# A change to a kernel

A Trainium2 kernel in raw Bass. Each change is traced through the code before it is run; then its result is given, and at the end why.

## The inputs

From the reference program:

~~~python
kernel_name = 'mk_flamingo_gated_d2_seqx_r4_5f97be'
~~~

The reference program's inputs, by name, type and shape:

~~~text
x: float32 [1, 2048, 256]
ctx_2048: float32 [1, 1601, 512]
mask_BxS2_if0: int32 [1, 1601]
g_xattn: float32 [2]
g_ffn: float32 [2]
L0_xattn_W_in: float32 [256, 256]
L0_xattn_b_in: float32 [256]
L0_xattn_g_res: float32 [256]
L0_xattn_g_init: float32 [512]
L0_ffn_base_w: float32 [256, 256]
L0_ffn_base_b: float32 [256]
L0_ffn_lora_A: float32 [256, 8]
L0_ffn_lora_B: float32 [8, 8, 256]
L0_ffn_router_w: float32 [8, 256]
L0_ffn_router_b: float32 [8]
L1_xattn_w_qkv: float32 [768, 256]
L1_xattn_w_proj: float32 [256, 256]
L1_xattn_b_proj: float32 [256]
L1_ffn_expert_weights: float32 [2048, 2]
L1_ffn_expert_indices: int32 [2048, 2]
L1_ffn_w1_A: float32 [512, 256]
L1_ffn_w1_B: float32 [512, 1024]
L1_ffn_w2_A: float32 [512, 1024]
L1_ffn_w2_B: float32 [512, 256]
~~~

## The kernel

This version passes the check below. Parts that the changes do not touch are left out, as marked.

~~~python
import math
from contextlib import ExitStack
import numpy as np
import concourse.bass as bass
from concourse import mybir
F32 = mybir.dt.float32
BF16 = mybir.dt.bfloat16
I32 = mybir.dt.int32
U32 = mybir.dt.uint32
ALU = mybir.AluOpType
ACT = mybir.ActivationFunctionType
AX = mybir.AxisListType.X
P = 128
T, C = 2048, 256
CC = C // P
NT = T // P
U = 4
NC = 1601
CT = -(-NC // P)
TAIL = NC - (CT - 1) * P
HEADS, D = 16, 16
G = 4
NG = HEADS // G
QB = 512
NQ = T // QB
KEYS = T + NC
KT = NT + CT
KPAD = KT * P
# ... lines 29 to 36 stand in the diff
NP = E // 2
R8 = 8
# ... lines 39 to 46 stand in the diff
    return P if kt < KT - 1 else TAIL
def build(nc, a, out):
# ... lines 49 to 56 stand in the diff
        def sb(name, shape, dtype=F32, stack=ctx):
            return stack.enter_context(nc.sbuf_tensor(name, shape, dtype))
        def sem(name):
            return ctx.enter_context(nc.semaphore(name))
        sc_ps = [ctx.enter_context(nc.psum_tensor(f"sc_ps{i}", [P, 2, 512], F32)) for i in range(2)]
        pv_ps = ctx.enter_context(nc.psum_tensor("pv_ps", [P, 512], F32))
        mx_ps = [ctx.enter_context(nc.psum_tensor(f"mx_ps{i}", [P, 512], F32)) for i in range(3)]
        tr_ps = mx_ps[2]
# ... lines 65 to 71 stand in the diff
        gates = sb("gates", [P, 4])
        gates_in = sb("gates_in", [P, 4])
        bn = sb("bn", [P, U, 6])
        mv = sb("mv", [P, NT, 2])
        lnv = sb("lnv", [P, NT])
        lns = sb("lns", [P, NT])
        rstd = sb("rstd", [P, NT])
# ... lines 79 to 81 left out
        tmp = [sb(f"tmp{u}", [P, C]) for u in range(U)]
        mvu = sb("mvu", [P, U, 2])
        xnew = [sb(f"xnew{u}", [P, C]) for u in range(U)]
        w_pr = sb("w_pr", [P, CC, C])
        b_pr = sb("b_pr", [P, C])
        attn = sb("attn", [P, NT, C])
# ... lines 88 to 101 stand in the diff
        for n in "abce":
            for s in ("xs_ready", "xT_mm", "hT_ready", "out_mm"):
                ph[n, s] = sem(f"{n}_{s}")
        lg_ready, ex_ready, m64_ready, m64_tr, m64_ev, lora_mm = (sem(n) for n in (
            "lg_ready", "ex_ready", "m64_ready", "m64_tr", "m64_ev", "lora_mm"))
        c_p0, c_r1, c_p1, c_p2, qk_out = (sem(n) for n in ("c_p0", "c_r1", "c_p1", "c_p2", "qk_out"))
        km_in = [sem(f"km_in{c}") for c in range(NCH)]
        kx_in = [sem(f"kx_in{c}") for c in range(NCH)]
        q_in = [sem(f"q_in{i}") for i in range(NQ)]
# ... lines 111 to 118 left out
        early = ExitStack()
        w_in = sb("w_in", [P, CC, C], F32, early)
        w_b0 = sb("w_b0", [P, CC, C + 2 * R8], F32, early)
        w_qkv = sb("w_qkv", [P, CC, 3 * C], F32, early)
        w_lb = sb("w_lb", [RK, C], F32, early)
        b_in, b_b0 = sb("b_in", [P, C], F32, early), sb("b_b0", [P, C], F32, early)
# ... lines 125 to 131 stand in the diff
        mask_i = sb("mask_i", [P, CT], I32, early)
        mask_f = sb("mask_f", [P, CT], F32, early)
        off = sb("off", [P, CT], F32, early)
        bidx = sb("bidx", [P, CT], F32, early)
        neg = sb("neg", [P, CT], F32, early)
        onesb = sb("onesb", [P, 1], BF16, early)
        bnd = sb("bnd", [P, NT], F32, early)
        off2 = sb("off2", [P, NT], F32, early)
        plug = sb("plug", [P, NT], F32, early)
        plug_i = sb("plug_i", [P, NT], U32, early)
        lg = [sb(f"lg{u}", [P, R8], F32, early) for u in range(U)]
        lmx = [sb(f"lmx{u}", [P, 1], F32, early) for u in range(U)]
        ex = [sb(f"ex{u}", [P, R8], F32, early) for u in range(U)]
        esum = [sb(f"esum{u}", [P, 1], F32, early) for u in range(U)]
        gate = [sb(f"gate{u}", [P, R8], BF16, early) for u in range(U)]
        m64 = [sb(f"m64{u}", [P, 2 * R8, R8], F32, early) for u in range(U)]
        m64T = [sb(f"m64T{u}", [RK, P], F32, early) for u in range(U)]
        later = ExitStack()
        PB = sb("PB", [P, 3, 4, T], BF16, later)
        CP = sb("CP", [P, 3, CC, CT * P], BF16, later)
        GB = sb("GB", [P, NT, C], F32, later)
        rest = [sb(f"rest{u}", [P, 4 * P], F32, later) for u in range(U)]
        later.close()
        iota = sb("iota", [P, T], F32, early)
        CK = sb("CK", [P, CT, C], F32, early)
        UU = sb("UU", [P, CT, C], F32, early)
        sb("to_PB_end", [P, 3 * 4 * T // 2 - T - 2 * CT * C], F32, early)
        HOT = sb("HOT", [P, CT, T], BF16, early)
# ... lines 160 to 164 left out
        QS = [sb(f"QS{i}", [P, G, QB], BF16, att) for i in range(NQ)]
        PX = [sb(f"PX{i}", [P, G, QB], F32, att) for i in range(PR)]
# ... lines 167 to 172 left out
        rcp = sb("rcp", [P, 4, G], F32, att)
# ... lines 174 to 183 left out
        XT = sb("XT", [P, CC, T], F32, moe)
        UT = sb("UT", [P, NP, QB], F32, moe)
        GE = [sb(f"GE{i}", [P, 2, QB], F32, moe) for i in range(2)]
        CB = sb("CB", [P, NP, QB], F32, moe)
        CB1 = sb("CB1", [P, QB], F32, moe)
        Z = sb("Z", [P, NP, QB], F32, moe)
# ... lines 190 to 203 left out
        for qb in range(NQ):
# ... lines 205 to 223 left out
        def wait_ring(pe, g, use):
            at = ring_at[use] - 3
            while at > -len(ring):
                before = ring[at]
                got = before and taken(g if at >= 0 else g - 1, before)
                if got:
                    pe.wait_ge(*got)
# ... lines 231 to 264 stand in the diff
            sp.wait_ge(pads_zero, 1)
# ... lines 266 to 293 stand in the diff
            load_q(0, 0)
            for c in range(NCH):
                load_k(KM, km_in, 0, c)
# ... lines 297 to 333 left out
            for k in range(2):
                sp.dma_start(idx[:, k, :], a["idx"][k:k + 1, :].to_broadcast([P, T])).then_inc(tok_in, 16)
                sp.dma_start(wts[:, k, :], a["wts"][k:k + 1, :].to_broadcast([P, T])).then_inc(tok_in, 16)
            with sp.Fori(0, NQ) as b:
                sp.wait_ge(y_done, b * 4 + 4 + Y0)
                sp.dma_start(out.rearrange("(j p) c -> p j c", p=P)[:, bass.ds(b * 4, 4), :],
                             X[:, bass.ds(b * 4, 4), :]).then_inc(y_out, 16)
# ... lines 341 to 363 stand in the diff
            pool.wait_ge(cv_in, 32)
            def copy_v(g, c):
                n = min(4, KT - 4 * c)
                r = P if 4 * c + n < KT else TAIL
                src = V[0:r, 4 * c:4 * c + n, bass.ds(g * G * D, G * D)].rearrange("p k (h d) -> p k h d", h=G)
# ... lines 369 to 375 left out
        @block.scalar
        def _(act):
# ... lines 378 to 385 stand in the diff
            act.dma_start(b_pr[:, :], a["b_pr"].to_broadcast([P, C])).then_inc(weights_in, 16)
            act.dma_start(b_rt[:, :], a["b_rt"].to_broadcast([P, R8])).then_inc(weights_in, 16)
            act.dma_start(g_ini[:, :], a["g_ini"].to_broadcast([P, C])).then_inc(weights_in, 16)
            act.dma_start(g_res[:, :], a["g_res"]).then_inc(weights_in, 16)
            act.dma_start(bn[:, 0, :], a["consts"][:, 0:6]).then_inc(weights_in, 16)
# ... lines 391 to 408 stand in the diff
                cols = slice(blk * QB, blk * QB + n)
                act.wait_ge(ck_tr, k + 1)
                act.activation(CP[:, 0, c, cols], tr_bank[k % 4][:, 0:n], ACT.Copy).then_inc(ck_p0, 1)
                act.wait_ge(ck_r1, k + 1)
                act.activation(CP[:, 1, c, cols], rest[k % 4][:, 0:n], ACT.Copy).then_inc(ck_p1, 1)
# ... lines 414 to 420 stand in the diff
                    ins.then_inc(ph["a", "hT_ready"], 1)
            run_slots(act, slot_a)
            def copy_hT(n, at):
                if at:
                    t, u = at
                    act.wait_ge(ph[n, "xT_mm"], t + 1)
# ... lines 427 to 441 stand in the diff
                if at := tile(i, u, 1):
                    t, w = at
                    act.wait_ge(ph["c", "out_mm"], t + 1)
                    act.activation(PB[:, 0, :, bass.ds(t * P, P)], out_bank[w].rearrange("p (k t) -> p k t", k=4), ACT.Copy).then_inc(c_p0, 1)
                if at := tile(i, u, 0):
                    t, w = at
                    act.wait_ge(c_r1, t + 1)
# ... lines 449 to 456 stand in the diff
                i = g * NQ + qb
                for kt in range(KT):
                    r = rows(kt)
                    for p in range(2):
# ... lines 461 to 463 left out
                        act.activation(PX[kt % PR][0:r, 2 * p:2 * p + 2, :], sc_ps[p][0:r, :, :], ACT.Exp,
                                       scale=D ** -0.5).then_inc(exp_done, 1)
# ... lines 466 to 472 stand in the diff
                act.activation(XT[:, :, bass.ds(b * QB + u * P, P)], mx_ps[u % 2][:, 0:C].rearrange("p (c t) -> p c t", c=CC),
                               ACT.Copy).then_inc(f_hT, 1)
            def token_block(b, last):
                for p in range(NP):
                    act.wait_ge(s1_mm, b * NP + p + 1)
# ... lines 478 to 485 left out
            with act.Fori(0, NQ - 1) as b:
                token_block(b, False)
            token_block(NQ - 1, True)
        @block.vector
# ... lines 490 to 499 stand in the diff
            def leave(n, per):
                assert cnt[0] == per, (cnt[0], per)
                fixed[0] += n * per
                base[0], cnt[0] = fixed[0], 0
# ... lines 504 to 510 stand in the diff
            v.wait_ge(cum_mm, 1)
            link(v.tensor_tensor_scan(off[:, :], ones[:, 0:CT], tr_bank[0][:, CT:2 * CT], 0.0, ALU.mult, ALU.add))
            link(v.tensor_tensor(out=off[:, :], in0=off[:, :], in1=tr_bank[0][:, CT:2 * CT], op=ALU.subtract))
# ... lines 514 to 523 stand in the diff
            link(v.tensor_scalar(crs[:, :], crs[:, :], u_scale, None, ALU.mult))
            v.wait_ge(weights_in, 16 * N_W)
# ... lines 526 to 538 stand in the diff
                cols = slice(blk * QB, blk * QB + n)
                v.wait_ge(ck_p0, k + 1)
# ... lines 541 to 554 stand in the diff
                link(v.reciprocal(rstd[:, :], lns[:, :]))
            def normalise(at, scale, done):
                if not at:
                    return
                t, u = at
                v.tensor_scalar(xs[u][:, :], X[:, t, :], mv[:, t, 0:1], scale[:, bass.ds(t, 1)],
                                ALU.subtract, ALU.mult).then_inc(done, 1)
# ... lines 562 to 569 stand in the diff
            v.tensor_scalar(lnv[:, :], rstd2[:, :], 1.0, 1e-5, ALU.mult, ALU.add).then_inc(sqrt_in, 1)
            v.wait_ge(sqrt_out, 3)
# ... lines 572 to 611 stand in the diff
                if at := tile(i, u, 0):
                    t, w = at
                    v.wait_ge(c_p0, t + 1)
                    v.tensor_tensor(out=rest[w][:, :].rearrange("p (k t) -> p k t", k=4),
                                    in0=out_bank[w].rearrange("p (k t) -> p k t", k=4), in1=PB[:, 0, :, bass.ds(t * P, P)],
                                    op=ALU.subtract).then_inc(c_r1, 1)
                    link(v.tensor_copy(V[:, t, :], tr_bank[w][:, C:2 * C]))
                    v.wait_ge(c_p1, t + 1)
                    v.tensor_tensor(out=PB[:, 2, :, bass.ds(t * P, P)], in0=rest[w][:, :].rearrange("p (k t) -> p k t", k=4),
# ... lines 621 to 628 stand in the diff
                        continue
                    c, q = divmod(n, 4 * G)
                    v.wait_ge(mx_mm, (g * NQ + qb + ahead) * M_OPS + n + 1)
                    v.reduce_max(mp[:, q, c:c + 1], ring_bank(("m", qb, kt, k))[:, 0:width(c)], AX).then_inc(mx_red, 1)
# ... lines 633 to 643 left out
                v.tensor_copy(mrow[:, :], ring_bank(("turn", qb, TURN, 0))[0:3 * G, :]).then_inc(mrow_ready, 1)
# ... lines 645 to 719 left out
            leave(NQ - 1, 2 * NP)
            token_block(NQ - 1, True)
        @block.tensor
# ... lines 723 to 729 stand in the diff
            pe.wait_ge(pads_zero, 1)
            pe.wait_ge(hot_ready, CT)
            for t in range(NT):
                for j in range(CT):
                    r = P if j < CT - 1 else TAIL
                    ins = mm2(tr_bank[1][:, t:t + 1], HOT[0:r, j, t * P:(t + 1) * P], onesb[0:r, :], j == 0, j == CT - 1)
            ins.then_inc(cnt_mm, 1)
            pe.wait_ge(cum2_in, 1)
# ... lines 738 to 744 stand in the diff
                if j:
                    ins = mm2(out_bank[j % 4][:, 0:C], lmat1, UU[:, j - 1, :], False, True)
                ins.then_inc(dep_mm, 1)
            for k in range(2 * 4):
# ... lines 749 to 753 left out
                for jj in range(min(4, CT - 4 * blk)):
                    ins = pe.transpose(tr_bank[k % 4][:, jj * P:(jj + 1) * P], CK[:, 4 * blk + jj, c * P:(c + 1) * P], ident)
                ins.then_inc(ck_tr, 1)
            pe.wait_ge(ck_p2, 8)
            def turn(n, at):
                if at:
                    t, u = at
                    pe.wait_ge(ph[n, "xs_ready"], t + 1)
                    for c in range(CC):
                        ins = pe.transpose(tr_bank[u][:, c * P:(c + 1) * P], xs[u][:, c * P:(c + 1) * P], ident)
                    ins.then_inc(ph[n, "xT_mm"], 1)
            def project(n, at, w, stop=True):
                t, u = at
                pe.wait_ge(ph[n, "hT_ready"], t + 1)
                for c in range(CC):
                    ins = mm2(out_bank[u][:, 0:C], hT[u][:, c, :], w[:, c, 0:C], c == 0, stop and c == CC - 1)
# ... lines 770 to 777 stand in the diff
            run_slots(pe, linear_slot("a", w_in))
            def base_and_router(at):
                if at:
                    t, u = at
                    pe.wait_ge(ph["b", "hT_ready"], t + 1)
                    for c in range(CC):
# ... lines 784 to 797 stand in the diff
                if at := tile(i, u, 2):
                    t, w = at
                    pe.wait_ge(ph["c", "hT_ready"], t + 1)
                    for c in range(CC):
                        mm2(tr_bank[w][:, C:2 * C], hT[w][:, c, :], w_qkv[:, c, 2 * C:3 * C], c == 0, c == CC - 1)
                    for k in range(4):
                        for c in range(CC):
# ... lines 805 to 810 stand in the diff
            def maxima(g, qb, kt, part):
                for k, (ahead, n) in list(enumerate(m_ops(kt)))[part]:
                    if isinstance(g, int) and not 0 <= g * NQ + qb + ahead < NG * NQ:
                        continue
                    c, q = divmod(n, 4 * G)
# ... lines 816 to 824 stand in the diff
            def turn_maxima(g, qb):
                pe.wait_ge(mst_ready, g * NQ + qb + 2)
                use = ("turn", qb, TURN, 0)
                wait_ring(pe, g, use)
                for t in range(4):
                    ins = pe.matmul(ring_bank(use)[0:3 * G, t * P:(t + 1) * P], mst[:, t, :, :].rearrange("p r h -> p (r h)"), ident_b[:, :],
                                    start=True, stop=True)
                ins.then_inc(mrow_mm, 1)
            def scores(g, qb, kt, p):
# ... lines 834 to 840 stand in the diff
                                    start=True, stop=True)
                ins.then_inc(qk_mm, 1)
            def weigh(g, qb, kt):
# ... lines 844 to 848 left out
                for h in range(G):
                    ins = pe.matmul(pv_ps[32 * h:32 * h + 32, :], Vg[0:r, kt, h, :], PX[kt % PR][0:r, h, :],
# ... lines 851 to 952 left out
def constants():
    logp = np.float32(-1e-3)
    dt = np.float32(-np.log(-np.expm1(logp)))
    factor = np.float64(np.exp(-dt))
    c = np.zeros((P, C_ALL), np.float32)
    q, p = np.arange(P)[:, None], np.arange(P)[None, :]
    c[:, C_ID:C_ID + P] = q == p
    c[:, C_TRI:C_TRI + P] = q <= p
    c[:, C_ONE:C_ONE + P] = 1
# ... lines 962 to 968 stand in the diff
    from concourse import mybir as _mybir
    from concourse.bass_utils import run_bass_kernel_spmd as _run
    x = {k: np.asarray(v) for k, v in inputs.items()}
    mask = np.zeros((CT * P,), np.int32)
    mask[:NC] = x["mask_BxS2_if0"][0]
# ... lines 974 to 988 stand in the diff
    }
    nc = _bacc.Bacc("TRN2", target_bir_lowering=False, num_devices=1)
# ... lines 991 to 999 left out
~~~

## The check

Each version is built for the chip and then run in the instruction-level simulator with its race detector on. The run must end, and the outputs must be finite and agree with the reference within bounds. A version can fail by a data race, a semaphore race, a deadlock, NaN or inf, wrong values, a read of memory that it has not written, or a refusal by the build. The simulator fills memory that was never written with NaN and refuses most reads of bytes that still belong to an earlier tile.

## Change 1, to the kernel above

~~~diff
--- before.py
+++ after.py
@@ -29,8 +29,9 @@
 CH = 512
 NCH = -(-KEYS // CH)
 SLOTS = 6
-K_PART = (0, 1, 2, 0, 1, 0)
-Q_PART = (0, 0, 0, 1, 1, 2)
+K_RUNS = ((0, 3), (0, 2), (0, 1))
+Q_RUNS = ((0, 3), (1, 2), (2, 1))
+K_LOADS, Q_LOADS = len(K_RUNS), SLOTS
 SR = SLOTS * D
 E, RK, FF = 8, 64, 1024
 NF = FF // P
@@ -39,8 +40,7 @@
 LN_EPS = 1e-5
 PR = 3
 C_ID, C_TRI, C_ONE, C_L0, C_L1, C_EC = 0, P, 2 * P, 3 * P, 4 * P, 5 * P
-C_IOTA = C_EC + NP
-C_ALL = C_IOTA + T
+C_ALL = C_EC + NP
 def width(c):
     return min(CH, KEYS - c * CH)
 def rows(kt):
@@ -49,8 +49,8 @@
     logp = np.float32(-1e-3)
     dt = np.float32(-np.log(-np.expm1(logp)))
     u_scale = float(np.float32(dt * np.exp(logp)) / dt)
-    qd = nc.dram_tensor("q_stack", (HEADS, SR, T), BF16)
-    kd = nc.dram_tensor("k_stack", (HEADS, SR, KPAD), BF16)
+    qd = nc.dram_tensor("q_parts", (3 * D, HEADS, T), BF16)
+    kd = nc.dram_tensor("k_parts", (3 * D, HEADS, KPAD), BF16)
     depool = nc.dram_tensor("depool", (CT * P, C), F32)
     ctx = ExitStack()
     with ctx:
@@ -65,7 +65,7 @@
         out_bank = [sc_ps[0][:, 0, :], sc_ps[0][:, 1, :], sc_ps[1][:, 0, :], sc_ps[1][:, 1, :]]
         tr_bank = [pv_ps[:, :], mx_ps[0][:, :], mx_ps[1][:, :], tr_ps[:, :]]
         X = sb("X", [P, NT, C])
-        cst = sb("cst", [P, C_IOTA])
+        cst = sb("cst", [P, C_ALL])
         ident, tri, ones = cst[:, C_ID:C_ID + P], cst[:, C_TRI:C_TRI + P], cst[:, C_ONE:C_ONE + P]
         lmat0, lmat1 = cst[:, C_L0:C_L0 + P], cst[:, C_L1:C_L1 + P]
         ident_b = sb("ident_b", [P, P], BF16)
@@ -88,14 +88,13 @@
         values = ExitStack()
         V = sb("V", [P, KT, C], F32, values)
         consts_in, x_in, ck_in, cv_in, mask_in = (sem(n) for n in ("consts_in", "x_in", "ck_in", "cv_in", "mask_in"))
-        weights_in = sem("weights_in")
+        weights_in, late_w_in, iota_ready = sem("weights_in"), sem("late_w_in"), sem("iota_ready")
         pads_zero, dve, acte, idb_ready = sem("pads_zero"), sem("dve"), sem("acte"), sem("idb_ready")
         tanh_done, sq_done = sem("tanh_done"), sem("sq_done")
         sqrt_in, sqrt_out = sem("sqrt_in"), sem("sqrt_out")
         cum_in, cum_mm, hot_ready, cnt_mm, cum2_in, cum2_mm, plug_ready = (sem(n) for n in (
             "cum_in", "cum_mm", "hot_ready", "cnt_mm", "cum2_in", "cum2_mm", "plug_ready"))
-        u_ready, dep_mm, dep_ev, dep_out, gathered, gb_ready = (sem(n) for n in (
-            "u_ready", "dep_mm", "dep_ev", "dep_out", "gathered", "gb_ready"))
+        u_ready, dep_mm, dep_ev, dep_out, gathered = (sem(n) for n in ("u_ready", "dep_mm", "dep_ev", "dep_out", "gathered"))
         ck_tr, ck_p0, ck_r1, ck_p1, ck_p2 = (sem(n) for n in ("ck_tr", "ck_p0", "ck_r1", "ck_p1", "ck_p2"))
         ck_out = sem("ck_out")
         ph = {}
@@ -125,7 +124,9 @@
         b_rt = sb("b_rt", [P, R8], F32, early)
         g_ini = sb("g_ini", [P, C], F32, early)
         g_res = sb("g_res", [P, CC], F32, early)
-        ss = sb("ss", [P, CT, 2], F32, early)
+        ss = sb("ss", [P, CT], F32, early)
+        bnc = sb("bnc", [P, CT, 6], F32, early)
+        mvc = sb("mvc", [P, CT, 2], F32, early)
         crs = sb("crs", [P, CT], F32, early)
         crt = sb("crt", [P, CT], F32, early)
         sq_junk = sb("sq_junk", [P, C], F32, early)
@@ -231,34 +232,35 @@
                     return
                 at -= 3
         XT_AT = [6, 12, 18, 24]
-        N_W = 13
+        DEP_PIECES = [slice(0, 5), slice(5, 9), slice(9, CT)]
+        N_W = 11
         TOKB = [slice(4 * i, 4 * i + 4) for i in range(NQ)]
         BODIES = NT // U
+        LOOPED = BODIES - 2
         def tile(i, u, ahead):
             t = i * U + u + ahead
             if isinstance(i, int) and not 0 <= t < NT:
                 return None
             return t, (u + ahead) % U
         def run_slots(eng, slot, enter=None, leave=None, mark=None):
-            for i in (-1,):
-                for u in range(U):
-                    slot(i, u)
+            for u in range(-2, U):
+                slot(-1, u)
             if mark:
                 mark()
-            with eng.Fori(0, BODIES - 1) as i:
+            with eng.Fori(0, LOOPED) as i:
                 if enter:
                     enter(i)
                 for u in range(U):
                     slot(i, u)
             if leave:
                 leave()
-            for u in range(U):
-                slot(BODIES - 1, u)
+            for i in range(LOOPED, BODIES):
+                for u in range(U):
+                    slot(i, u)
         @block.sync
         def _(sp):
-            sp.dma_start(cst[:, :], a["consts"][:, 0:C_IOTA]).then_inc(consts_in, 16)
+            sp.dma_start(cst[:, :], a["consts"][:, :]).then_inc(consts_in, 16)
             sp.dma_start(mask_i[:, :], a["mask"]).then_inc(mask_in, 16)
-            sp.dma_start(iota[:, :], a["consts"][:, C_IOTA:C_ALL]).then_inc(consts_in, 16)
             full = (CT - 1) * P
             sp.dma_start(CK[:, 0:CT - 1, :], a["ctx"][0:full, 0:C].rearrange("(j p) c -> p j c", p=P)).then_inc(ck_in, 16)
             sp.dma_start(V[:, NT:KT - 1, :], a["ctx"][0:full, C:2 * C].rearrange("(j p) c -> p j c", p=P)).then_inc(cv_in, 16)
@@ -266,28 +268,37 @@
             sp.dma_start(CK[0:TAIL, CT - 1, :], a["ctx"][full:NC, 0:C]).then_inc(ck_in, 16)
             sp.dma_start(V[0:TAIL, KT - 1, :], a["ctx"][full:NC, C:2 * C]).then_inc(cv_in, 16)
             sp.dma_start(X[:, :, :], a["x"].rearrange("(j p) c -> p j c", p=P)).then_inc(x_in, 16)
-            sp.wait_ge(dep_ev, CT)
-            sp.dma_start(depool.rearrange("(j p) c -> p j c", p=P), UU[:, :, :]).then_inc(dep_out, 16)
+            sp.dma_start(w_qkv[:, :, :], a["w_qkv"].rearrange("(c p) n -> p c n", p=P)).then_inc(late_w_in, 16)
+            sp.dma_start(w_pr[:, :, :], a["w_pr"].rearrange("(c p) n -> p c n", p=P)).then_inc(late_w_in, 16)
+            for j in DEP_PIECES:
+                sp.wait_ge(dep_ev, j.stop)
+                sp.dma_start(depool.rearrange("(j p) c -> p j c", p=P)[:, j, :], UU[:, j, :]).then_inc(dep_out, 16)
             sp.wait_ge(ck_p2, 2 * 4)
-            for s in range(SLOTS):
-                for c in range(CC):
-                    sp.dma_start(kd[8 * c:8 * c + 8, D * s:D * s + D, T:KPAD], CP[:, K_PART[s], c, :]).then_inc(ck_out, 16)
+            for s in range(3):
+                sp.dma_start(kd[D * s:D * s + D].rearrange("(c d) h t -> (d h) c t", c=CC)[:, :, T:KPAD], CP[:, s, :, :]).then_inc(ck_out, 16)
             with sp.Fori(0, NT // U) as i:
                 sp.wait_ge(c_p2, i * U + U)
                 tok = bass.ds(i * QB, QB)
-                for s in range(SLOTS):
-                    for c in range(CC):
-                        sp.dma_start(kd[8 * c:8 * c + 8, D * s:D * s + D, tok], PB[:, K_PART[s], CC + c, tok]).then_inc(qk_out, 16)
-                        sp.dma_start(qd[8 * c:8 * c + 8, D * s:D * s + D, tok], PB[:, Q_PART[s], c, tok]).then_inc(qk_out, 16)
-            sp.wait_ge(ck_out, 16 * SLOTS * CC)
-            sp.wait_ge(qk_out, 16 * SLOTS * CC * 2 * (NT // U))
+                for s in range(3):
+                    sp.dma_start(kd[D * s:D * s + D].rearrange("(c d) h t -> (d h) c t", c=CC)[:, :, tok], PB[:, s, CC:2 * CC, tok]).then_inc(qk_out, 16)
+                    sp.dma_start(qd[D * s:D * s + D].rearrange("(c d) h t -> (d h) c t", c=CC)[:, :, tok], PB[:, s, 0:CC, tok]).then_inc(qk_out, 16)
+            sp.wait_ge(ck_out, 16 * 3)
+            sp.wait_ge(qk_out, 16 * 6 * BODIES)
             sp.wait_ge(c_p2, NT)
             def load_q(g, qb):
-                sp.dma_start(QS[qb][0:SR, :, :], qd[bass.ds(g * G, G), :, qb * QB:(qb + 1) * QB]
-                             .rearrange("h p q -> p h q")).then_inc(q_in[qb], 16)
+                at = 0
+                for part, n in Q_RUNS:
+                    for _ in range(n):
+                        src = qd[D * part:D * part + D, bass.ds(g * G, G), qb * QB:(qb + 1) * QB]
+                        sp.dma_start(QS[qb][at:at + D, :, :], src).then_inc(q_in[qb], 16)
+                        at += D
             def load_k(dst, done, g, c):
                 cols = slice(c * CH, c * CH + width(c))
-                sp.dma_start(dst[0:SR, :, cols], kd[bass.ds(g * G, G), :, cols].rearrange("h p k -> p h k")).then_inc(done[c], 16)
+                at = 0
+                for part, n in K_RUNS:
+                    src = kd[D * part:D * (part + n), bass.ds(g * G, G), cols]
+                    sp.dma_start(dst[at:at + n * D, :, cols], src).then_inc(done[c], 16)
+                    at += n * D
             def load_m(j):
                 sp.wait_ge(mrow_ready, j + 1)
                 sp.dma_start(QS[(j if isinstance(j, int) else 0) % NQ][SR:SR + 3, :, :], mrow[:, :]).then_inc(m_in, 16)
@@ -341,23 +352,20 @@
             sp.wait_ge(y_out, 16 * NQ)
         @block.gpsimd
         def _(pool):
+            pool.iota(iota[:, :], [[1, T]], 0, 0, allow_small_or_imprecise_dtypes=True).then_inc(iota_ready, 1)
             pool.memset(CK[:, CT - 1, :], 0.0)
             pool.memset(V[:, KT - 1, :], 0.0)
             for u in range(U):
                 pool.memset(m64[u][:, R8:2 * R8, :], 0.0)
             pool.memset(onesb[:, :], 1.0).then_inc(pads_zero, 1)
-            pool.wait_ge(dep_out, 16)
+            pool.wait_ge(dep_out, 16 * len(DEP_PIECES))
             pool.wait_ge(plug_ready, 1)
             for t in range(NT):
                 pool.indirect_dma_start(out=GB[:, t, :], out_offset=None, in_=depool[:, :],
                                         in_offset=bass.IndirectOffsetOnAxis(ap=plug_i[:, t:t + 1], axis=0)).then_inc(gathered, 16)
-            pool.wait_ge(gathered, 16 * NT)
-            pool.wait_ge(weights_in, 16 * N_W)
-            pool.tensor_tensor(out=GB[:, :, :], in0=GB[:, :, :], in1=b_in[:, :].unsqueeze(1).to_broadcast([P, NT, C]),
-                               op=ALU.add).then_inc(gb_ready, 1)
             pool.wait_ge(c_p2, NT)
-            pool.wait_ge(qk_out, 16 * SLOTS * CC * 2 * (NT // U))
-            pool.wait_ge(ck_out, 16 * SLOTS * CC)
+            pool.wait_ge(qk_out, 16 * 6 * BODIES)
+            pool.wait_ge(ck_out, 16 * 3)
             pool.memset(KX[SR:SR + 32, :, :], 1.0).then_inc(fill_done, 1)
             pool.wait_ge(fill_done, 1)
             pool.memset(Vg[:, :, :, D:2 * D], 1.0).then_inc(fill_done, 1)
@@ -378,8 +386,6 @@
             act.dma_start(gates_in[:, 0:4], a["gates"].to_broadcast([P, 4])).then_inc(weights_in, 16)
             act.dma_start(w_in[:, :, :], a["w_in"].rearrange("(c p) n -> p c n", p=P)).then_inc(weights_in, 16)
             act.dma_start(w_b0[:, :, :], a["w_b0"].rearrange("(c p) n -> p c n", p=P)).then_inc(weights_in, 16)
-            act.dma_start(w_qkv[:, :, :], a["w_qkv"].rearrange("(c p) n -> p c n", p=P)).then_inc(weights_in, 16)
-            act.dma_start(w_pr[:, :, :], a["w_pr"].rearrange("(c p) n -> p c n", p=P)).then_inc(weights_in, 16)
             act.dma_start(w_lb[:, :], a["w_lb"]).then_inc(weights_in, 16)
             act.dma_start(b_in[:, :], a["b_in"].to_broadcast([P, C])).then_inc(weights_in, 16)
             act.dma_start(b_b0[:, :], a["b_b0"].to_broadcast([P, C])).then_inc(weights_in, 16)
@@ -391,18 +397,13 @@
             act.wait_ge(weights_in, 16 * N_W)
             act.activation(gates[:, :], gates_in[:, :], ACT.Tanh).then_inc(tanh_done, 1)
             act.wait_ge(ck_in, 32)
-            act.wait_ge(cv_in, 32)
             for j in range(CT):
-                for h, src in enumerate((CK[:, j, :], V[:, NT + j, :])):
-                    act.activation(sq_junk[:, :], src, ACT.Square, accum_out=ss[:, j, h:h + 1]).then_inc(sq_done, 1)
-                    act.wait_ge(sq_done, 2 * j + h + 1)
+                act.activation(sq_junk[:, :], CK[:, j, :], ACT.Square, accum_out=ss[:, j:j + 1]).then_inc(sq_done, 1)
+                act.wait_ge(sq_done, j + 1)
             def sqrt(dst, src, n):
                 act.wait_ge(sqrt_in, n)
                 act.activation(dst, src, ACT.Sqrt).then_inc(sqrt_out, 1)
             sqrt(crt[:, :], crs[:, :], 1)
-            for j in range(CT):
-                act.wait_ge(dep_mm, min(j + 2, CT))
-                act.activation(UU[:, j, :], out_bank[j % 4][:, 0:C], ACT.Copy).then_inc(dep_ev, 1)
             for k in range(2 * 4):
                 blk, c = divmod(k, CC)
                 n = min(4, CT - 4 * blk) * P
@@ -414,7 +415,7 @@
             sqrt(lns[:, :], lnv[:, :], 2)
             sqrt(lns[:, :], lnv[:, :], 3)
             def slot_a(i, u):
-                if at := tile(i, u, 3):
+                if at := tile(i, u, 4):
                     act.wait_ge(ph["a", "xT_mm"], at[0] + 1)
                     for c in range(CC):
                         ins = act.activation(hT[at[1]][:, c, :], tr_bank[at[1]][:, c * P:(c + 1) * P], ACT.Copy, scale=g_res[:, c:c + 1])
@@ -427,15 +428,15 @@
                     act.activation(hT[u][:, :, :].rearrange("p c t -> p (c t)"), tr_bank[u][:, 0:C], ACT.Copy).then_inc(ph[n, "hT_ready"], 1)
             sqrt(lns[:, :], lnv[:, :], 4)
             def slot_b(i, u):
-                if at := tile(i, u, 2):
+                if at := tile(i, u, 3):
                     t, w = at
                     act.wait_ge(lg_ready, t + 1)
                     act.activation(ex[w][:, :], lg[w][:, :], ACT.Exp, accum_out=esum[w][:, :]).then_inc(ex_ready, 1)
-                if at := tile(i, u, 1):
+                if at := tile(i, u, 2):
                     t, w = at
                     act.wait_ge(m64_tr, t + 1)
                     act.activation(m64T[w][:, :], tr_bank[w][0:RK, C:C + P], ACT.Copy, scale=2.0).then_inc(m64_ev, 1)
-                copy_hT("b", tile(i, u, 4))
+                copy_hT("b", tile(i, u, 5))
             run_slots(act, slot_b)
             sqrt(lns[:, :], lnv[:, :], 5)
             def slot_c(i, u):
@@ -449,8 +450,8 @@
                     act.activation(PB[:, 1, :, bass.ds(t * P, P)], rest[w][:, :].rearrange("p (k t) -> p k t", k=4), ACT.Copy).then_inc(c_p1, 1)
                 copy_hT("c", tile(i, u, 3))
             run_slots(act, slot_c)
-            act.wait_ge(qk_out, 16 * SLOTS * CC * 2 * (NT // U))
-            act.wait_ge(ck_out, 16 * SLOTS * CC)
+            act.wait_ge(qk_out, 16 * 6 * BODIES)
+            act.wait_ge(ck_out, 16 * 3)
             act.wait_ge(c_p2, NT)
             act.sem_inc(exp_done, EXP0)
             def block_exps(g, qb):
@@ -466,7 +467,7 @@
             with act.Fori(0, NG) as g:
                 for qb in range(NQ):
                     block_exps(g, qb)
-            run_slots(act, lambda i, u: copy_hT("e", tile(i, u, 3)))
+            run_slots(act, lambda i, u: copy_hT("e", tile(i, u, 4)))
             sqrt(lns[:, :], lnv[:, :], 6)
             def keep_xT(b, u):
                 act.wait_ge(f_tr, b * 4 + u + 1)
@@ -490,10 +491,14 @@
         def _(v):
             cnt = [0]
             base = [0]
-            def link(ins):
+            def steps(ins):
                 cnt[0] += 1
                 ins.then_inc(dve, 1)
-                v.wait_ge(dve, base[0] + cnt[0])
+                return cnt[0]
+            def after(n):
+                v.wait_ge(dve, base[0] + n)
+            def link(ins):
+                after(steps(ins))
             def enter(i, per):
                 base[0] = fixed[0] + i * per
                 cnt[0] = 0
@@ -504,7 +509,7 @@
             def mark():
                 fixed[0] = base[0] + cnt[0]
             fixed = [0]
-            v.wait_ge(consts_in, 32)
+            v.wait_ge(consts_in, 16)
             link(v.tensor_copy(ident_b[:, :], ident))
             v.wait_ge(mask_in, 16)
             v.tensor_copy(mask_f[:, :], mask_i[:, :]).then_inc(cum_in, 1)
@@ -514,10 +519,28 @@
             link(v.scalar_tensor_tensor(out=bidx[:, :], in0=off[:, :], scalar=-1.0, in1=tr_bank[0][:, 0:CT], op0=ALU.add, op1=ALU.add))
             link(v.tensor_scalar(neg[:, :], bidx[:, :], 0.0, float(T), ALU.is_lt, ALU.mult))
             link(v.tensor_tensor(out=bidx[:, :], in0=bidx[:, :], in1=neg[:, :], op=ALU.add))
+            v.wait_ge(iota_ready, 1)
             for j in range(CT):
                 v.tensor_scalar(HOT[:, j, :], iota[:, :], bidx[:, j:j + 1], None, ALU.is_equal).then_inc(hot_ready, 1)
-            v.wait_ge(sq_done, 2 * CT)
-            link(v.tensor_tensor(out=crs[:, :], in0=ss[:, :, 0], in1=ss[:, :, 1], op=ALU.add))
+            v.wait_ge(cnt_mm, 1)
+            v.tensor_scalar(bnd[:, :], tr_bank[1][:, 0:NT], 1.0, None, ALU.min).then_inc(cum2_in, 1)
+            v.wait_ge(cum2_mm, 1)
+            link(v.tensor_tensor_scan(off2[:, :], ones[:, 0:NT], tr_bank[2][:, NT:2 * NT], 0.0, ALU.mult, ALU.add))
+            link(v.tensor_tensor(out=off2[:, :], in0=off2[:, :], in1=tr_bank[2][:, NT:2 * NT], op=ALU.subtract))
+            link(v.scalar_tensor_tensor(out=plug[:, :], in0=off2[:, :], scalar=-1.0, in1=tr_bank[2][:, 0:NT], op0=ALU.add, op1=ALU.add))
+            v.tensor_scalar(plug_i[:, :], plug[:, :], 0.0, float(NC - 1), ALU.max, ALU.min).then_inc(plug_ready, 1)
+            v.wait_ge(cv_in, 32)
+            for j in range(CT):
+                steps(v.bn_stats(bnc[:, j, :], V[:, NT + j, :]))
+                if j:
+                    after(cnt[0] - 1)
+                    steps(v.bn_aggr(mvc[:, j - 1, :], bnc[:, j - 1, :]))
+            after(cnt[0])
+            link(v.bn_aggr(mvc[:, CT - 1, :], bnc[:, CT - 1, :]))
+            link(v.tensor_tensor(out=crt[:, :], in0=mvc[:, :, 0], in1=mvc[:, :, 0], op=ALU.mult))
+            link(v.tensor_tensor(out=crt[:, :], in0=crt[:, :], in1=mvc[:, :, 1], op=ALU.add))
+            v.wait_ge(sq_done, CT)
+            link(v.scalar_tensor_tensor(out=crs[:, :], in0=crt[:, :], scalar=float(C), in1=ss[:, :], op0=ALU.mult, op1=ALU.add))
             v.tensor_scalar(crs[:, :], crs[:, :], 1.0 / (2 * C), 1e-5, ALU.mult, ALU.add).then_inc(sqrt_in, 1)
             v.wait_ge(sqrt_out, 1)
             link(v.reciprocal(crs[:, :], crt[:, :]))
@@ -526,13 +549,11 @@
             for j in range(CT):
                 v.scalar_tensor_tensor(out=UU[:, j, :], in0=CK[:, j, :], scalar=crs[:, j:j + 1], in1=g_ini[:, :],
                                        op0=ALU.mult, op1=ALU.mult).then_inc(u_ready, 1)
-            v.wait_ge(cnt_mm, 1)
-            v.tensor_scalar(bnd[:, :], tr_bank[1][:, 0:NT], 1.0, None, ALU.min).then_inc(cum2_in, 1)
-            v.wait_ge(cum2_mm, 1)
-            link(v.tensor_tensor_scan(off2[:, :], ones[:, 0:NT], tr_bank[2][:, NT:2 * NT], 0.0, ALU.mult, ALU.add))
-            link(v.tensor_tensor(out=off2[:, :], in0=off2[:, :], in1=tr_bank[2][:, NT:2 * NT], op=ALU.subtract))
-            link(v.scalar_tensor_tensor(out=plug[:, :], in0=off2[:, :], scalar=-1.0, in1=tr_bank[2][:, 0:NT], op0=ALU.add, op1=ALU.add))
-            v.tensor_scalar(plug_i[:, :], plug[:, :], 0.0, float(NC - 1), ALU.max, ALU.min).then_inc(plug_ready, 1)
+            for j in range(CT):
+                v.wait_ge(dep_mm, min(j + 2, CT))
+                v.tensor_tensor(out=UU[:, j, :].rearrange("p (h d) -> p d h", h=HEADS),
+                                in0=out_bank[j % 4][:, 0:C].rearrange("p (d h) -> p d h", h=HEADS),
+                                in1=b_in[:, :].rearrange("p (h d) -> p d h", h=HEADS), op=ALU.add).then_inc(dep_ev, 1)
             for k in range(2 * 4):
                 blk, c = divmod(k, CC)
                 n = min(4, CT - 4 * blk) * P
@@ -541,14 +562,38 @@
                 v.tensor_tensor(out=rest[k % 4][:, 0:n], in0=tr_bank[k % 4][:, 0:n], in1=CP[:, 0, c, cols], op=ALU.subtract).then_inc(ck_r1, 1)
                 v.wait_ge(ck_p1, k + 1)
                 v.tensor_tensor(out=CP[:, 2, c, cols], in0=rest[k % 4][:, 0:n], in1=CP[:, 1, c, cols], op=ALU.subtract).then_inc(ck_p2, 1)
-            def update(u, t, o, bias, gate):
-                link(v.tensor_tensor(out=tmp[u][:, :], in0=o, in1=bias, op=ALU.add))
-                link(v.scalar_tensor_tensor(out=xnew[u][:, :], in0=tmp[u][:, :], scalar=gates[:, gate:gate + 1], in1=X[:, t, :], op0=ALU.mult, op1=ALU.add))
-                link(v.bn_stats(bn[:, u, :], xnew[u][:, :]))
-                v.tensor_scalar(X[:, t, :], xnew[u][:, :], 1.0, None, ALU.mult).then_inc(dve, 1)
-                cnt[0] += 1
-                link(v.bn_aggr(mvu[:, u, :], bn[:, u, :]))
-                link(v.tensor_scalar(mv[:, t, :], mvu[:, u, :], 1.0, None, ALU.mult))
+            def update(fresh, stats, n, bias, gate, beside, source, ahead):
+                beside = iter(beside)
+                def between():
+                    for step in beside:
+                        step()
+                        return
+                if stats:
+                    ts, us = stats
+                    n_stats = steps(v.bn_stats(bn[:, us, :], xnew[us][:, :]))
+                if fresh:
+                    tf, uf = fresh
+                    v.wait_ge(lora_mm if n == "b" else ph[n, "out_mm"], tf + 1)
+                    n_sum = steps(v.tensor_tensor(out=tmp[uf][:, :], in0=out_bank[uf][:, 0:C], in1=bias(tf), op=ALU.add))
+                between()
+                if stats:
+                    after(n_stats)
+                    steps(v.tensor_scalar(X[:, ts, :], xnew[us][:, :], 1.0, None, ALU.mult))
+                    n_aggr = steps(v.bn_aggr(mvu[:, us, :], bn[:, us, :]))
+                between()
+                if fresh:
+                    after(n_sum)
+                    n_new = steps(v.scalar_tensor_tensor(out=xnew[uf][:, :], in0=tmp[uf][:, :], scalar=gates[:, gate:gate + 1],
+                                                         in1=X[:, tf, :], op0=ALU.mult, op1=ALU.add))
+                between()
+                if stats:
+                    after(n_aggr)
+                    steps(v.tensor_scalar(mv[:, ts, :], mvu[:, us, :], 1.0, None, ALU.mult))
+                for step in beside:
+                    step()
+                source(ahead)
+                if fresh:
+                    after(n_new)
             def layernorm_scale(n):
                 v.tensor_scalar(lnv[:, :], mv[:, :, 1], 1.0, LN_EPS, ALU.mult, ALU.add).then_inc(sqrt_in, 1)
                 v.wait_ge(sqrt_out, n)
@@ -562,8 +607,12 @@
             v.wait_ge(x_in, 16)
             mark()
             for t in range(NT):
-                link(v.bn_stats(bn[:, t % U, :], X[:, t, :]))
-                link(v.bn_aggr(mv[:, t, :], bn[:, t % U, :]))
+                steps(v.bn_stats(bn[:, t % U, :], X[:, t, :]))
+                if t:
+                    after(cnt[0] - 1)
+                    steps(v.bn_aggr(mv[:, t - 1, :], bn[:, (t - 1) % U, :]))
+            after(cnt[0])
+            link(v.bn_aggr(mv[:, NT - 1, :], bn[:, (NT - 1) % U, :]))
             layernorm_scale(2)
             link(v.tensor_tensor(out=rstd2[:, :], in0=rstd[:, :], in1=rstd[:, :], op=ALU.mult))
             link(v.tensor_tensor(out=rstd2[:, :], in0=rstd2[:, :], in1=mv[:, :, 1], op=ALU.mult))
@@ -572,40 +621,59 @@
             link(v.reciprocal(rstd2[:, :], lns[:, :]))
             link(v.tensor_tensor(out=rstd[:, :], in0=rstd[:, :], in1=rstd2[:, :], op=ALU.mult))
             v.wait_ge(tanh_done, 1)
-            v.wait_ge(gb_ready, 1)
             def slots(slot, per):
-                run_slots(v, slot, lambda i: enter(i, per * U), lambda: leave(BODIES - 1, per * U), mark)
+                run_slots(v, slot, lambda i: enter(i, per * U), lambda: leave(LOOPED, per * U), mark)
+                after(cnt[0])
                 mark()
-            def linear_slots(n, source, bias, gate):
+            def linear_slots(n, source, bias, gate, ready=lambda: None):
                 def slot(i, u):
-                    if at := tile(i, u, 0):
-                        t, w = at
-                        v.wait_ge(ph[n, "out_mm"], t + 1)
-                        update(w, t, out_bank[w][:, 0:C], bias(t), gate)
-                    source(tile(i, u, 4))
+                    fresh, stats = tile(i, u, 1), tile(i, u, 0)
+                    if fresh and not stats:
+                        ready()
+                    update(fresh, stats, n, bias, gate, [], source, tile(i, u, 5))
                 slots(slot, 6)
-            linear_slots("a", lambda at: normalise(at, rstd, ph["a", "xs_ready"]), lambda t: GB[:, t, :], 0)
+            linear_slots("a", lambda at: normalise(at, rstd, ph["a", "xs_ready"]), lambda t: GB[:, t, :], 0,
+                         lambda: v.wait_ge(gathered, 16 * NT))
             layernorm_scale(4)
             def slot_b(i, u):
-                if at := tile(i, u, 2):
-                    t, w = at
-                    v.wait_ge(ph["b", "out_mm"], t + 1)
-                    link(v.tensor_tensor(out=lg[w][:, :], in0=out_bank[w][:, C:C + R8], in1=b_rt[:, :], op=ALU.add))
-                    link(v.reduce_max(lmx[w][:, :], lg[w][:, :], AX))
-                    v.tensor_scalar(lg[w][:, :], lg[w][:, :], lmx[w][:, :], None, ALU.subtract).then_inc(lg_ready, 1)
-                if at := tile(i, u, 1):
-                    t, w = at
-                    v.wait_ge(ex_ready, t + 1)
-                    link(v.reciprocal(esum[w][:, :], esum[w][:, :]))
-                    link(v.tensor_scalar(gate[w][:, :], ex[w][:, :], esum[w][:, :], None, ALU.mult))
-                    v.tensor_tensor(out=m64[w][:, 0:R8, :],
-                                    in0=out_bank[w][:, C + R8:C + 2 * R8].unsqueeze(1).to_broadcast([P, R8, R8]),
-                                    in1=gate[w][:, :].unsqueeze(2).to_broadcast([P, R8, R8]), op=ALU.mult).then_inc(m64_ready, 1)
-                if at := tile(i, u, 0):
-                    t, w = at
-                    v.wait_ge(lora_mm, t + 1)
-                    update(w, t, out_bank[w][:, 0:C], b_b0[:, :], 1)
-                normalise(tile(i, u, 4), rstd, ph["b", "xs_ready"])
+                beside = []
+                at3, at2 = tile(i, u, 3), tile(i, u, 2)
+                number = {}
+                if at3:
+                    t3, w3 = at3
+                    def logits():
+                        v.wait_ge(ph["b", "out_mm"], t3 + 1)
+                        number["lg"] = steps(v.tensor_tensor(out=lg[w3][:, :], in0=out_bank[w3][:, C:C + R8], in1=b_rt[:, :], op=ALU.add))
+                    def logits_max():
+                        after(number["lg"])
+                        number["max"] = steps(v.reduce_max(lmx[w3][:, :], lg[w3][:, :], AX))
+                    def logits_less_max():
+                        after(number["max"])
+                        v.tensor_scalar(lg[w3][:, :], lg[w3][:, :], lmx[w3][:, :], None, ALU.subtract).then_inc(lg_ready, 1)
+                if at2:
+                    t2, w2 = at2
+                    def one_over_sum():
+                        v.wait_ge(ex_ready, t2 + 1)
+                        number["rcp"] = steps(v.reciprocal(esum[w2][:, :], esum[w2][:, :]))
+                    def gate_weights():
+                        after(number["rcp"])
+                        number["gate"] = steps(v.tensor_scalar(gate[w2][:, :], ex[w2][:, :], esum[w2][:, :], None, ALU.mult))
+                    def gated_rows():
+                        after(number["gate"])
+                        v.tensor_tensor(out=m64[w2][:, 0:R8, :],
+                                        in0=out_bank[w2][:, C + R8:C + 2 * R8].unsqueeze(1).to_broadcast([P, R8, R8]),
+                                        in1=gate[w2][:, :].unsqueeze(2).to_broadcast([P, R8, R8]), op=ALU.mult).then_inc(m64_ready, 1)
+                if at2:
+                    one_over_sum()
+                if at3:
+                    logits()
+                if at2:
+                    gate_weights()
+                    beside.append(gated_rows)
+                if at3:
+                    beside += [logits_max, logits_less_max]
+                update(tile(i, u, 1), tile(i, u, 0), "b", lambda t: b_b0[:, :], 1, beside,
+                       lambda at: normalise(at, rstd, ph["b", "xs_ready"]), tile(i, u, 6))
             slots(slot_b, 10)
             layernorm_scale(5)
             def slot_c(i, u):
@@ -621,8 +689,8 @@
                                     in1=PB[:, 1, :, bass.ds(t * P, P)], op=ALU.subtract).then_inc(c_p2, 1)
                 normalise(tile(i, u, 4), rstd, ph["c", "xs_ready"])
             slots(slot_c, 1)
-            v.wait_ge(qk_out, 16 * SLOTS * CC * 2 * (NT // U))
-            v.wait_ge(ck_out, 16 * SLOTS * CC)
+            v.wait_ge(qk_out, 16 * 6 * BODIES)
+            v.wait_ge(ck_out, 16 * 3)
             def maxima(g, qb, kt, part=slice(0, None)):
                 for k, (ahead, n) in list(enumerate(m_ops(kt)))[part]:
                     if isinstance(g, int) and not 0 <= g * NQ + qb + ahead < NG * NQ:
@@ -723,7 +791,7 @@
         def _(pe):
             def mm2(o, l, r, start=True, stop=True):
                 return pe.matmul(o, l, r, start=start, stop=stop)
-            pe.wait_ge(consts_in, 32)
+            pe.wait_ge(consts_in, 16)
             pe.wait_ge(cum_in, 1)
             mm2(tr_bank[0][:, 0:CT], tri, mask_f[:, :])
             mm2(tr_bank[0][:, CT:2 * CT], ones, mask_f[:, :]).then_inc(cum_mm, 1)
@@ -738,7 +806,7 @@
             mm2(tr_bank[2][:, 0:NT], tri, bnd[:, :])
             mm2(tr_bank[2][:, NT:2 * NT], ones, bnd[:, :]).then_inc(cum2_mm, 1)
             for j in range(CT):
-                pe.wait_ge(u_ready, CT)
+                pe.wait_ge(u_ready, j + 1)
                 if j >= 4:
                     pe.wait_ge(dep_ev, j - 3)
                 ins = mm2(out_bank[j % 4][:, 0:C], lmat0, UU[:, j, :], True, j == 0)
@@ -770,8 +838,8 @@
                 return ins
             def linear_slot(n, w):
                 def slot(i, u):
-                    turn(n, tile(i, u, 3))
-                    if at := tile(i, u, 2):
+                    turn(n, tile(i, u, 4))
+                    if at := tile(i, u, 3):
                         project(n, at, w).then_inc(ph[n, "out_mm"], 1)
                 return slot
             pe.wait_ge(weights_in, 16 * N_W)
@@ -784,14 +852,16 @@
                         mm2(out_bank[u][:, C:C + 2 * R8], hT[u][:, c, :], w_b0[:, c, C:C + 2 * R8], c == 0, c == CC - 1)
                     project("b", at, w_b0, stop=False).then_inc(ph["b", "out_mm"], 1)
             def slot_b(i, u):
-                base_and_router(tile(i, u, 3))
-                if at := tile(i, u, 1):
+                at = tile(i, u, 2)
+                if at:
                     t, w = at
                     pe.wait_ge(m64_ready, t + 1)
                     pe.transpose(tr_bank[w][:, C:C + P], m64[w][:, :, :].rearrange("p e r -> p (e r)"), ident).then_inc(m64_tr, 1)
+                turn("b", tile(i, u, 5))
+                base_and_router(tile(i, u, 4))
+                if at:
                     pe.wait_ge(m64_ev, t + 1)
                     mm2(out_bank[w][:, 0:C], m64T[w][:, :], w_lb[:, :], False, True).then_inc(lora_mm, 1)
-                turn("b", tile(i, u, 4))
             run_slots(pe, slot_b)
             def slot_c(i, u):
                 turn("c", tile(i, u, 3))
@@ -805,6 +875,7 @@
                             ins = mm2(out_bank[w][:, k * P:(k + 1) * P], w_qkv[:, c, k * P:(k + 1) * P], hT[w][:, c, :],
                                       c == 0, c == CC - 1)
                     ins.then_inc(ph["c", "out_mm"], 1)
+            pe.wait_ge(late_w_in, 32)
             run_slots(pe, slot_c)
             pe.wait_ge(c_p2, NT)
             pe.sem_inc(pv_mm, PV0)
@@ -816,9 +887,9 @@
                     t, h = divmod(q, G)
                     gj, qj = g + (qb + ahead) // NQ, (qb + ahead) % NQ
                     if n == 0:
-                        pe.wait_ge(q_in[qj], 16 * (gj + 1))
+                        pe.wait_ge(q_in[qj], 16 * Q_LOADS * (gj + 1))
                     if q == 0 and qj == 0:
-                        pe.wait_ge(km_in[c], 16 * (gj + 1))
+                        pe.wait_ge(km_in[c], 16 * K_LOADS * (gj + 1))
                     wait_ring(pe, g, ("m", qb, kt, k))
                     pe.matmul(ring_bank(("m", qb, kt, k))[:, 0:width(c)], QS[qj][0:SR, h, t * P:(t + 1) * P],
                               KM[0:SR, h, c * CH:c * CH + width(c)], start=True, stop=True).then_inc(mx_mm, 1)
@@ -834,7 +905,7 @@
                 i = g * NQ + qb
                 r = rows(kt)
                 if qb == 0 and p == 0 and kt % 4 == 0:
-                    pe.wait_ge(kx_in[kt // 4], 16 * (g + 1))
+                    pe.wait_ge(kx_in[kt // 4], 16 * K_LOADS * (g + 1))
                 pe.wait_ge(exp_done, i * 2 * KT + 2 * kt + p - 1 + EXP0)
                 for h in (2 * p, 2 * p + 1):
                     ins = pe.matmul(sc_ps[p][0:r, h % 2, :], KX[0:SR + 3, h, kt * P:kt * P + r], QS[qb][0:SR + 3, h, :],
@@ -962,7 +1033,6 @@
     c[:, C_L0:C_L0 + P] = np.where(q <= p, factor ** np.maximum(p - q, 0), 0)
     c[:, C_L1:C_L1 + P] = factor ** (p + P - q)
     c[:, C_EC:C_EC + NP] = 2 * np.arange(NP)[None, :] + q // RK
-    c[:, C_IOTA:] = np.arange(T)
     return c
 def kernel(**inputs):
     import concourse.bacc as _bacc
@@ -974,15 +1044,18 @@
     w1b = np.zeros((E, P, FF), np.float32)
     for e in range(E):
         w1b[e, RK * (e % 2):RK * (e % 2) + RK] = x["L1_ffn_w1_B"].reshape(E, RK, FF)[e]
+    w_qkv = x["L1_xattn_w_qkv"].T
+    def by_dim(w):
+        return w.reshape(-1, HEADS, D).transpose(0, 2, 1).reshape(-1, C)
     arrays = {
-        "x": x["x"][0], "ctx": x["ctx_2048"][0], "mask": mask.reshape(CT, P).T, "consts": constants(),
+        "x": x["x"][0], "ctx": np.concatenate([by_dim(x["ctx_2048"][0, :, :C]), x["ctx_2048"][0, :, C:]], 1), "mask": mask.reshape(CT, P).T, "consts": constants(),
         "gates": np.stack([x["g_xattn"], x["g_ffn"]], 1).reshape(1, 4),
         "w_in": x["L0_xattn_W_in"].T, "b_in": x["L0_xattn_b_in"][None], "g_res": x["L0_xattn_g_res"].reshape(CC, P).T,
-        "g_ini": x["L0_xattn_g_init"][None, :C],
+        "g_ini": by_dim(x["L0_xattn_g_init"][None, :C]),
         "w_b0": np.concatenate([x["L0_ffn_base_w"].T, x["L0_ffn_router_w"].T, x["L0_ffn_lora_A"]], 1),
         "b_b0": x["L0_ffn_base_b"][None], "b_rt": x["L0_ffn_router_b"][None],
         "w_lb": x["L0_ffn_lora_B"].reshape(RK, C),
-        "w_qkv": x["L1_xattn_w_qkv"].T, "w_pr": x["L1_xattn_w_proj"].T, "b_pr": x["L1_xattn_b_proj"][None],
+        "w_qkv": np.concatenate([by_dim(w_qkv[:, :C]), by_dim(w_qkv[:, C:2 * C]), w_qkv[:, 2 * C:]], 1), "w_pr": x["L1_xattn_w_proj"].T, "b_pr": x["L1_xattn_b_proj"][None],
         "idx": x["L1_ffn_expert_indices"].T, "wts": x["L1_ffn_expert_weights"].T,
         "w1a": x["L1_ffn_w1_A"].T, "w1b": w1b,
         "w2a": x["L1_ffn_w2_A"].reshape(E, RK, FF).transpose(2, 0, 1), "w2b": x["L1_ffn_w2_B"],
~~~

### Trace

1. Hunks in order.
 - Constants: `K_RUNS`/`Q_RUNS` replace the part tables; `C_IOTA` goes.
 - DRAM: `q_parts`, `k_parts` of (48, 16, ·).
 - Semaphores: `late_w_in`, `iota_ready` come; `gb_ready` goes.
 - SBUF: `ss` halves; `bnc`, `mvc` new.
 - `N_W` 13 to 11, `LOOPED` = 2, new `run_slots`.
 - Sync: iota load dropped, two weight loads moved in, depool in three pieces, new store and load patterns.
 - Pool: iota built there, `GB` add removed.
 - ACT: V squares and `dep_ev` copies dropped, aheads raised in a, b, e.
 - Vector: `steps`/`after`, plug block moved up, bn path for V, `dep_ev` work, pipelined `update`, new `slot_b`.
 - PE: `u_ready` j+1, aheads, `slot_b` order, `late_w_in`, load-count waits.
 - Host: `by_dim` permutation.

2. Slot ranges. Let s = 4i+u. The prologue runs s = -6..-1, the loop s = 0..7, the static tail s = 8..15. Ahead 6 gives t = 0..5, then 6..13, then 14, 15. Ahead 0 gives nothing, 0..7, 8..15. The largest looped t is 7+6 = 13, so no loop index exceeds 15. `(u + ahead) % U` at u=-2, ahead 6 is 0, equal to t % 4. Every tile is met once.

3. Counts on `dve`. A full `update` has bn_stats, sum, X write, bn_aggr, xnew, mv: 6. `slot_b` adds logits, max, reciprocal, gate: 10. Both match `slots(..., 6)` and `slots(slot_b, 10)`, and `leave(LOOPED, per * U)` adds two trips. In slot_c the single `link` matches 1. All numbers kept by `after` are used inside the same slot, so `base` cannot move under them. Closed.

4. Does `update` read unfinished data? `xnew[us]` was written in the preceding slot, which ends with `after(n_new)`. The sum is awaited by `after(n_sum)`, bn_stats by `after(n_stats)`, bn_aggr by `after(n_aggr)`. The last mv write is covered by `after(cnt[0])` in `slots`, before `layernorm_scale`. The Trainium skill says same-engine read-after-write on the Vector engine needs a semaphore; each has one.

5. Phase a buffers. Vector slot s normalises t = s+5 into `xs[t%4]`, last used by tile s+1; `v.wait_ge(... ph[n, "out_mm"], tf + 1)` with tf = s+1 precedes it, and out_mm follows that transpose. At s=-1, t=4 waits for tile 0. PE projects t into `out_bank[t%4]` at slot t-3; the earlier content t-4 is summed in Vector slot t-5 and awaited before normalise(t), whose xs_ready leads through xT_mm to hT_ready(t). `tr_bank`: turn(t+4) on PE comes in slot t, after project(t) waited for hT_ready(t). `hT`: xT_mm(t) follows project(t-4) on PE, and matmuls complete in order. Closed. Phase e uses the same three aheads (4, 4/3, 5); its Vector and PE call lines are left out.

6. Phase b, can the slots deadlock? PE slot s waits m64_ready(s+2) (Vector slot s), xs_ready(s+5) (Vector s-1), hT_ready(s+4) (ACT s-1), m64_ev(s+2) (ACT s). Vector slot s waits ex_ready(s+2) (ACT s-1), out_mm(s+3) (PE s-1), lora_mm(s+1) (PE s-1). ACT slot s waits lg_ready(s+3) (Vector s), m64_tr(s+2) and xT_mm(s+5) (PE s); both PE instructions stand before PE's m64_ev wait. No cycle.

7. Phase b reuse. Base of s+4 overwrites `out_bank[s%4]`, summed in Vector slot s-1. The normalise of s+4, in Vector s-2, is too early to show that sum over. But PE has already waited m64_ready(s+2), produced in Vector slot s, so the sum is over; at s=11, with turn absent, that wait is still there. Turn(s+5) writes bank (s+1)%4, where m64T(s+1) was read; PE waited m64_ev(s+1) at the end of slot s-1. `m64[w]` for s+2 was last read by the transpose of s-2; the lora_mm(s+1) wait precedes `gated_rows`. `xs` for s+6 replaces s+2, covered by out_mm(s+3). `lg`, `ex`, `esum` at distance four are covered by ex_ready and lg_ready. Lora accumulates with start False on bits set by its own project; no start comes into that bank between. Logits and gated rows are read before m64_ready, hence before lora writes that bank, so no collision.

8. Depool. PE at j now waits u_ready j+1 and reads `UU[j]`, `UU[j-1]`. Vector rewrites `UU[j]` only after `dep_mm` min(j+2, 13), when matmul j+1 has finished with it. Bank j%4 is reused behind dep_ev j-3; evacuation j-4 needs dep_mm j-2, so no deadlock. Operands are one PSUM and one SBUF input, fp32, legal for the Vector engine. `b_in` is read after the Vector weights wait, and 13-2 = 11 loads remain. DMA pieces follow dep_ev 5, 9, 13; Pool waits 48.

9. The moved plug block waits cnt_mm, then cum2_mm; PE issues both before the depool, needing only hot_ready and cum2_in. Gathers into `GB`, which overlays `HOT`, still wait plug_ready, after cnt_mm. `ready()` is called once at s=-1, with the wait for 256 on gathered.

10. V statistics. After bn_stats j=1 count is 2 and `after(1)` covers stats 0; for j=2 count is 4 and `after(3)` covers stats 1. C·(mean²+var) is the sum of squares. `crt` is free until ACT writes it after sqrt_in. cv_in 32 is awaited. `bn[:, 0, :]` is preloaded by an ACT DMA; the weights wait comes before the X loop.

11. iota: [P, T] fp32, values to 2047 exact, produced by Pool and awaited by iota_ready before HOT. consts_in now has one DMA and waits 16. `late_w_in` 32 guards w_qkv, and w_pr on the same PE stream.

12. Space: ss -52, bnc +312, mvc +104 bytes, +364 in all; the full total cannot be formed. PB, CP, GB overlays begin at the same point as iota, so their alignment is kept.

13. Layout. `by_dim` puts column d·16+h. Chunk c, partition p then is d = 8c + p//16, h = p%16; `"(c d) h t -> (d h) c t"` with c=2 gives exactly that, merging equal strides. Shapes [128, 2, 1664] and [128, 2, 512] agree. The UU write swaps (d h) back to (h d), with b_in in original order. q and k columns of w_qkv are permuted, v is not; `g_ini` is. Runs expand to 0,1,2,0,1,0 and 0,0,0,1,1,2, the old tables.

14. Load counts: km/kx 3 DMAs, waits 48(g+1); q 6, waits 96(g+1). Stores: ck_out 3·16; qk_out 6·16·4. Only full totals are awaited, so no partial count satisfies a wait as long as the next group's loads are issued after it. Other waits on these in omitted lines cannot be judged.

15. Forecast: no fault followed to a failure. The riskiest access is base_and_router's overwrite of `out_bank[s%4]`, closed by `pe.wait_ge(m64_ready, t + 1)` earlier in the slot. The expectation is a pass, with residual doubt about omitted lines and space.

Verdict before the run: it passes the check (chance of passing: 84 in 100).

### Result

The version passed the check.

## Why change 1 passed

A near version failed with a data race:

~~~text
RaceCondition: Single-core race (core 0)
READ(GB) without proper synchronization with prior op WRITE(GB) that updates gathered to 16, but this READ only waited on gathered >= 0. The prior op is SDMA packets on SWDGE queue 0 (qPoolDynamic) engines 0,1,2,3,4,5,6,7,8,9,10,11,12,13,14,15 (#0 on engine 0).
Prior Instruction I-647 :  PL DMACopy out=[dt.float32@GB_set:[[4096, 128], [1, 256]]] in=[dt.float32@depool_set:[[256, 1664], [1, 256]], dt.uint32@plug_i_set:[[16, 128], [1, 1]], R[Pool_last_index_645]] queue=qPoolDynamic mode=Copy oob_is_err=True cce_op=AluOpType.bypass single_packet=False ant_dge_precooked=False  update:S[gathered]+=16
[cut]
~~~

From that version to this one:

~~~diff
--- before.py
+++ after.py
@@ -622,9 +622,6 @@
             link(v.tensor_tensor(out=rstd[:, :], in0=rstd[:, :], in1=rstd2[:, :], op=ALU.mult))
             v.wait_ge(tanh_done, 1)
-            def slots(slot, per, ready=lambda: None):
-                def full():
-                    mark()
-                    ready()
-                run_slots(v, slot, lambda i: enter(i, per * U), lambda: leave(LOOPED, per * U), full)
+            def slots(slot, per):
+                run_slots(v, slot, lambda i: enter(i, per * U), lambda: leave(LOOPED, per * U), mark)
                 after(cnt[0])
                 mark()
@@ -632,6 +629,8 @@
                 def slot(i, u):
                     fresh, stats = tile(i, u, 1), tile(i, u, 0)
+                    if fresh and not stats:
+                        ready()
                     update(fresh, stats, n, bias, gate, [], source, tile(i, u, 5))
-                slots(slot, 6, ready)
+                slots(slot, 6)
             linear_slots("a", lambda at: normalise(at, rstd, ph["a", "xs_ready"]), lambda t: GB[:, t, :], 0,
                          lambda: v.wait_ge(gathered, 16 * NT))
~~~

The easiest break is the first read of `GB`. The passing code has no separate `GB` add on Pool; the Vector engine reads `GB[:, t, :]` directly as `bias(tf)` in `update`. That read comes before the loop: `run_slots` starts with `for u in range(-2, U)` at i = -1, and `tile(i, u, 1)` gives tile 0 at u = 3. So the wait must stand before the last prologue slot's `update`.

`if fresh and not stats: ready()` does this. Only at that slot is `fresh` tile 0 while `stats` is None, and `ready` is `v.wait_ge(gathered, 16 * NT)`, which is 256.

The near version passed `ready` through `full`, which `run_slots` calls as `mark()` after all six prologue slots. Tile 0's sum had already been issued. The message fits: READ(GB) against the indirect DMA I-647 into `GB`, where the read "only waited on gathered >= 0". The part printed here shows the writer and not the reader; the reader is very likely tile 0's `tensor_tensor`.

The message faults a read that waited for no completion of the gather. The deciding rule is in the Trainium skill ("DMA: Bandwidth & Descriptors"): DMA data has landed only once the full completion count has arrived.

On a chip. No chip run of this version is shown, and a pass in the simulator leaves that open.

The trace in hindsight. The forecast was right. Step 9 decides it: "`ready()` is called once at s=-1, with the wait for 256 on gathered"; 16 × 16 = 256, and step 2 gives the slot numbers. Step 15 names another access, `out_bank`, as the riskiest; the near run points at `GB`.

Step 9 holds one false phrase, "needing only hot_ready and cum2_in". PE also waits `pe.wait_ge(pads_zero, 1)`, and before it `consts_in` and `cum_in`; none of these depends on the depool, so the conclusion stands. Step 10's counts (2 with `after(1)`, 4 with `after(3)`) hold only when counted from the start of the V block: nine links stand before it, so `cnt[0]` is really 11 and 13 there; the distances, and so the conclusion, are unchanged.

Steps 5, 12 and 14 rest partly on left-out lines (phase e, the space total, further waits). The pass settles the doubt about space, and for the simulator the one about those waits.

To carry over. When software pipelining moves a tile's first read into a prologue, check that the wait for its DMA stands before that read and not in a hook called between prologue and loop.
